# A change to a kernel

A Trainium2 kernel in raw Bass. Each change is traced through the code before it is run; then its result is given, and at the end why.

## The inputs

From the reference program:

~~~python
kernel_name = 'mk_conv_attn_hybrid_d2_conv_nchw256_r4_436eb7'
~~~

The reference program's inputs, by name, type and shape:

~~~text
x: float32 [16, 64, 16, 16]
L0_conv_W1: float32 [64, 64]
L0_conv_b1: float32 [64]
L0_conv_Wl: float32 [9, 256, 128]
L0_conv_bl: float32 [9, 128]
L0_conv_Wr: float32 [9, 256, 128]
L0_conv_Wf: float32 [128, 256]
L0_conv_bf: float32 [256]
L0_conv_W2: float32 [64, 64]
L0_conv_b2: float32 [64]
L1_attn_W_in: float32 [64, 256]
L1_attn_b_in: float32 [256]
L1_attn_W_conv: float32 [128, 128]
L1_attn_b_conv: float32 [128]
L1_attn_A_log: float32 [128, 16]
L1_attn_W_bc: float32 [128, 32]
L1_attn_b_bc: float32 [32]
L1_attn_W_dt: float32 [128, 128]
L1_attn_b_dt: float32 [128]
L1_attn_W_out: float32 [128, 64]
L1_attn_b_out: float32 [64]
L1_ffn_Wr: float32 [64, 8]
L1_ffn_br: float32 [8]
L1_ffn_ln_g: float32 [8, 64]
L1_ffn_ln_b: float32 [8, 64]
L1_ffn_W1: float32 [8, 64, 256]
L1_ffn_b1: float32 [8, 256]
L1_ffn_W2: float32 [8, 256, 64]
L1_ffn_b2: float32 [8, 64]
~~~

## The kernel

This version passes the check below. Parts that the changes do not touch are left out, as marked.

~~~python
import concourse.bass as bass
from concourse import mybir
from contextlib import ExitStack
B, D, HW = 16, 64, 256
HALF = B // 2
G = HALF
T = 2 * HW
HID, NODES, NE = 128, 64, 9
NODE = {"A": (0, 32), "B": (32, 48), "C": (48, 64)}
EDGES = [("A", "B"), ("B", "A"), ("A", "C"), ("C", "A"), ("B", "C"), ("C", "B"), ("A", "A"), ("B", "B"), ("C", "C")]
INNER, ST = 128, 16
BLK = INNER // ST
NBLK = INNER // BLK
SLOTS = NBLK // 2
CHUNKS = 4
BY_PE = (12, 13, 14, 15)
EXP_ORDER = (0, 1, 2, 3, 4, 5, 6, 7, 8, 12, 9, 10, 13, 11, 14, 15)
EXP, FH = 8, 256
KC = FH // 128
NROWS = EXP * KC + NE + 2 + 1 + 1 + 1 + EXP + 1 + EXP + EXP
EPS = 1e-5
R, _at = {}, 0
# ... lines 23 to 27 left out
SEMS = """ld_x0 ld_x1 ld_rows ld_wgn ld_wr ld_wl ld_wf ld_wssm ld_ffn ld_dup
# ... lines 29 to 33 left out
dtz_mm b_mm c_rep_mm sp_abs sp_exp sp_ln sp_relu cs dt u dt_out u_out dt_in0 dt_in1 dt_in2 dt_pe u_in0 u_in1 u_in2 u_in3 col0 aexp
bm scan cm ysum
yg po t1 cen2 sq2 var2 ln2 rs2 lnq rq tn xn2 xh2 xl2
lg m1 dd ex s1 ms1 o1 e2 m2 s2 s2r ms2 o2 den rden num wt wn vhi vlo wtr wtc wb_mm wb
f1 gl f2 me acc out_sem""".split()
def rep(ap, axis, n):
    v = ap.unsqueeze(axis)
    return v.broadcast_to([*v.shape[:axis], n, *v.shape[axis + 1:]])
def build(nc, x, cW1, cb1, Wl, bl, Wr, Wf, bf, cW2, cb2, W_in, b_in, W_conv, b_conv, A_log, W_bc, b_bc,
          W_dt, b_dt, W_out, b_out, fWr, fbr, ln_g, ln_b, W1, b1, W2, b2, out):
    fp32, f32r = mybir.dt.float32, mybir.dt.float32r
    ALU = mybir.AluOpType
    ACT = mybir.ActivationFunctionType
    AX = mybir.AxisListType.X
    dt_dram = nc.dram_tensor("dt_scratch", (2, BLK, NBLK, T), fp32, kind="Internal").ap()
    u_dram = nc.dram_tensor("u_scratch", (2, BLK, NBLK, T), fp32, kind="Internal").ap()
    ctx = ExitStack()
    with ctx:
        def sb(name, shape, dt=fp32):
            return ctx.enter_context(nc.sbuf_tensor(name, shape, dt))
        S = {n: ctx.enter_context(nc.semaphore(n)) for n in SEMS}
        def since(eng, name, count):
            if count <= 0:
                return
            eng.wait_ge(S[name], count)
        def so_far(g, ahead):
            return min(g + ahead, G)
# ... lines 61 to 80 left out
        selD = sb("selD", [128, len(BY_PE), 128])
# ... lines 82 to 100 left out
        Wrt = sb("Wrt", [128, 2, EXP])
        brs = sb("brs", [128, EXP])
# ... lines 103 to 114 left out
        dts = sb("dts", [128, 2, T])
# ... lines 116 to 118 left out
        RING = 8
# ... lines 120 to 125 left out
        tns = sb("tns", [128, HW])
        xnt2 = sb("xnt2", [64, T])
        X2 = sb("X2", [128, T], f32r)
        rt = sb("rt", [128, 12, 4, EXP])
        rv = sb("rv", [128, 8, 4])
        ones_r = sb("ones_r", [1, 128])
        vv = sb("vv", [128, 2, 2, 2, EXP])
        wT = sb("wT", [32, HW], f32r)
        wbs = sb("wbs", [128, EXP, HW])
        hb = sb("hb", [128, 4, T])
        mes = sb("mes", [128, 4, HW])
        acc = sb("accs", [128, 2, HW])
        def within(buf, at, shape):
            n = 1
            for d in shape:
                n *= d
            names = "abcd"[:len(shape)]
            view = buf[:, at:at + n]
            if len(shape) > 1:
                view = view.rearrange("p (" + " ".join(names) + ") -> p " + " ".join(names), **dict(zip(names[1:], shape[1:])))
            return view, at + n
# ... lines 147 to 151 left out
        Wrs_raw, at = within(buf0, 0, [NE, 2, HID])
        Wls, at = within(buf0, at, [NE, 2, HID])
        hT, at = within(buf0, at, [2, B, NODES])
        Wrsum, at = within(buf1, 0, [3, 2, HID])
        rT, at = within(buf1, at, [B, NODES])
        selWf, at = within(buf1[0:32], at, [EXP, 2, 64])
        Wfs, at = within(buf1, at, [HW])
        bfs, at = within(buf1, at, [HW])
        Wcv, at = within(buf1, at, [INNER])
        Asel, at = within(buf1, at, [ST, BLK])
        cb1s, at = within(buf1, at, [NODES])
        cW1bd, at = within(buf1, at, [2 * NODES])
        rows, at = within(buf1[0:NROWS], at, [128])
        assert at <= NBLK * T
        P = ctx.enter_context(nc.psum_tensor("P", [128, 8, 512], fp32))
        BB = 2
        XD, XA, XB, XC, YS = 3, 4, 5, 6, 7
# ... lines 169 to 171 left out
        gp = nc.gpsimd
        def node_edges(t):
            return [i for i, (_, d) in enumerate(EDGES) if d == t]
# ... lines 175 to 195 left out
        def sp_out(sp_, g, p):
            sp_.wait_ge(S["acc"], EXP * (g + 1))
            for h in range(2):
                sp_.dma_start(ov[h, :, g:g + 1, :], acc[64 * h:64 * h + 64, p:p + 1, :]).then_inc(S["out_sem"], 16)
# ... lines 200 to 215 left out
            def row(name, ap, off=0):
                sp_.dma_start(rows[R[name] + off:R[name] + off + ap.shape[0], 0:ap.shape[-1]], ap).then_inc(S["ld_rows"], 16)
# ... lines 218 to 246 left out
        def step_input(eng, by, g, p):
            eng.wait_ge(S["sp_ln"], g + 1)
            eng.wait_ge(S["sp_relu"], g + 1)
            since(eng, "dt_out", 16 * (g - 1))
            since(eng, "dt_pe", len(BY_PE) * (g - 1))
            by.tensor_tensor(dts[:, p, :], rl[:, :], sp[:, :], ALU.add).then_inc(S["dt"], 1)
            eng.wait_ge(S["dt"], g + 1)
            by.tensor_tensor(u[:, :], dts[:, p, :], xc[:, p, :], ALU.mult).then_inc(S["u"], 1)
        def pool_restart(eng, g, c):
            if 4 * c not in BY_PE:
                eng.wait_ge(S[f"dt_in{c}"], 16 * (g + 1))
            gp.memset(av[:, 4 * c:4 * c + 4, :].rearrange("p m (h f) -> p m h f", h=2)[:, :, :, 0:1], 0.0).then_inc(S["col0"], 1)
        def pool_slot(eng, g, p, n):
            eng.wait_ge(S["scan"], SLOTS * g + n + 1)
            if n == 0:
                eng.wait_ge(S["cs"], g + 1)
            at = (SLOTS * g + n) % RING
            gp.tensor_tensor(hs[:, at, :, :], hs[:, at, :, :],
                             rep(Cs[:, p, :], 1, 2), ALU.mult).then_inc(S["cm"], 1)
        def pool_acc(eng, g, p, e):
            eng.wait_ge(S["me"], EXP * g + e + 1)
            if e == 0:
                since(eng, "out_sem", 32 * g)
                prev = t1[:, p, :]
            else:
                eng.wait_ge(S["acc"], EXP * g + e)
                prev = acc[:, p, :]
            gp.tensor_tensor(acc[:, p, :], prev, mes[:, e % 4, :], ALU.add).then_inc(S["acc"], 1)
        def pool_router(eng, g):
            eng.wait_ge(S["o2"], g + 1)
            gp.tensor_tensor(rt[:, 9], rt[:, 8], rep(rv[:, 2], 2, EXP), ALU.mult).then_inc(S["num"], 1)
            eng.wait_ge(S["num"], g + 1)
            gp.tensor_tensor(rt[:, 10], rt[:, 9], rt[:, 4], ALU.add).then_inc(S["wt"], 1)
            eng.wait_ge(S["wt"], g + 1)
            eng.wait_ge(S["rden"], g + 1)
            gp.tensor_tensor(rt[:, 11], rt[:, 10], rep(rv[:, 5], 2, EXP), ALU.mult).then_inc(S["wn"], 1)
# ... lines 283 to 285 left out
            gp.tensor_copy(vv[:, :, :, 0, :].bitcast(f32r), w4).then_inc(S["vhi"], 1)
            eng.wait_ge(S["vhi"], g + 1)
            gp.tensor_tensor(vv[:, :, :, 1, :], w4, vv[:, :, :, 0, :], ALU.subtract).then_inc(S["vlo"], 1)
        @block.gpsimd
        def _(eng):
# ... lines 291 to 310 left out
            gp.affine_select(out=gsel[:, :], in_=gsel[:, :], compare_op=ALU.is_ge, fill=0.0, base=0,
                             pattern=[[-BLK, NBLK]], channel_multiplier=1).then_inc(S["k_sel"], 1)
            gp.affine_select(out=selWf[:, :, :, :], in_=selWf[:, :, :, :], compare_op=ALU.not_equal, fill=1.0, base=0,
                             pattern=[[-1, EXP], [-2 * EXP, 2], [0, 64]], channel_multiplier=1).then_inc(S["k_sel"], 1)
# ... lines 315 to 317 left out
            gp.affine_select(out=gsel[:, :], in_=gsel[:, :], compare_op=ALU.is_ge, fill=0.0, base=BLK - 1,
                             pattern=[[BLK, NBLK]], channel_multiplier=-1).then_inc(S["k_sel"], 1)
            gp.affine_select(out=selWf[:, :, :, :], in_=selWf[:, :, :, :], compare_op=ALU.not_equal, fill=1.0, base=-EXP,
                             pattern=[[-1, EXP], [-2 * EXP, 2], [0, 64]], channel_multiplier=1).then_inc(S["k_sel"], 1)
            gp.memset(epst[:, :], EPS).then_inc(S["k_misc"], 1)
            gp.memset(eps2t[:, :], EPS * EPS).then_inc(S["k_misc"], 1)
            gp.memset(onet[:, :], 1.0).then_inc(S["k_misc"], 1)
            gp.memset(ones_r[:, :], 1.0).then_inc(S["k_misc"], 1)
            for e in range(EXP):
                gp.memset(rank[:, :, e:e + 1], float(EXP - e)).then_inc(S["k_misc"], 1)
            eng.wait_ge(S["k_ident"], 1)
            gp.tensor_tensor(cen_m[:, :], ident[:, :], avg_m[:, :], ALU.subtract).then_inc(S["k_misc"], 1)
            for k, m in enumerate(BY_PE):
                gp.tensor_copy(selD[:, k, :].rearrange("p (s e) -> p s e", e=BLK),
                               rep(ident[:, BLK * m:BLK * m + BLK], 1, ST)).then_inc(S["k_seld"], 1)
            eng.wait_ge(S["ld_wr"], 32)
            for ti, t in enumerate("ABC"):
                e0, e1, e2 = node_edges(t)
                gp.tensor_tensor(Wrsum[:, ti], Wrs_raw[:, e0], Wrs_raw[:, e1], ALU.add).then_inc(S["wrs_ready"], 1)
            eng.wait_ge(S["wrs_ready"], 3)
            for ti, t in enumerate("ABC"):
                gp.tensor_tensor(Wrsum[:, ti], Wrsum[:, ti], Wrs_raw[:, node_edges(t)[2]], ALU.add).then_inc(S["wrs_ready"], 1)
            eng.wait_ge(S["ld_ffn"], 32)
            eng.wait_ge(S["cols_ev"], 1)
# ... lines 342 to 349 left out
            def body(i, p, nxt, nxt2, prev):
                q = 1 - p
                def weighted(lo):
                    if prev is not None:
                        for e in range(lo, lo + 2):
                            pool_acc(eng, prev, q, e)
                pool_slot(eng, i, p, 0)
                if nxt is not None:
                    step_input(eng, gp, nxt, q)
                pool_restart(eng, i, 2)
                pool_slot(eng, i, p, 1)
                if prev is not None:
                    pool_router(eng, prev)
                pool_slot(eng, i, p, 2)
                pool_slot(eng, i, p, 3)
                pool_slot(eng, i, p, 4)
                weighted(0)
                pool_slot(eng, i, p, 5)
                weighted(2)
                pool_slot(eng, i, p, 6)
                if nxt is not None and i > 0:
                    pool_restart(eng, nxt, 0)
                    pool_restart(eng, nxt, 1)
                weighted(4)
                pool_slot(eng, i, p, 7)
                if nxt is not None and i == 0:
                    pool_restart(eng, nxt, 0)
                    pool_restart(eng, nxt, 1)
                weighted(6)
# ... lines 379 to 383 left out
        def act_lnA1(eng, g, bank=XD):
            eng.wait_ge(S["cen1"], g + 1)
            since(eng, "var1", g)
            a_.activation(sq[:, :], P[:, bank, 0:HW], ACT.Square).then_inc(S["sq1"], 1)
        def act_lnA2(eng, g, bank=XD):
            eng.wait_ge(S["var1"], g + 1)
            since(eng, "xn1", g)
            a_.activation(rs[:, :], P[:, bank, HW:T], ACT.Ln, bias=epst[:, 0:1]).then_inc(S["ln1"], 1)
            eng.wait_ge(S["ln1"], g + 1)
            a_.activation(rs[:, :], rs[:, :], ACT.Exp, scale=-0.5).then_inc(S["rs1"], 1)
        def act_siluz(eng, g):
            eng.wait_ge(S["z_mm"], g + 1)
            since(eng, "c_rep_mm", g - 1)
            since(eng, "b_mm", g - 1)
            since(eng, "u", g - 1)
            a_.activation(xc[:, g % 2, :], P[:, XA, :], ACT.Silu, bias=bz[:, 0:1]).then_inc(S["xc"], 1)
        def act_silug(eng, g):
            eng.wait_ge(S["g_mm"], g + 1)
            since(eng, "yg", g - 2)
            a_.activation(sg[:, g % 3, :], P[:, XC, :], ACT.Silu, bias=cols[:, R["b_in"] + 1:R["b_in"] + 2]).then_inc(S["sg"], 1)
        def act_abs(eng, g):
            eng.wait_ge(S["dtz_mm"], g + 1)
            since(eng, "dt", g)
            a_.activation(sp[:, :], P[:, XA, :], ACT.Abs, bias=cols[:, R["b_dt"]:R["b_dt"] + 1]).then_inc(S["sp_abs"], 1)
        def act_softplus(eng, g):
            eng.wait_ge(S["sp_abs"], g + 1)
            a_.activation(sp[:, :], sp[:, :], ACT.Exp, scale=-1.0).then_inc(S["sp_exp"], 1)
            eng.wait_ge(S["sp_exp"], g + 1)
            a_.activation(sp[:, :], sp[:, :], ACT.Ln, bias=onet[:, 0:1]).then_inc(S["sp_ln"], 1)
        def act_c(eng, g, p):
            eng.wait_ge(S["c_rep_mm"], g + 1)
            since(eng, "cm", SLOTS * (g - 1))
            a_.activation(Cs[:, p, :], P[:, XC, :], ACT.Identity, bias=bbcol[:, 1:2]).then_inc(S["cs"], 1)
        def act_decay(eng, g, *blocks):
            for m in blocks:
                steps = av[:, m, :].rearrange("p (h f) -> p h f", h=2)[:, :, 1:HW]
                if m in BY_PE:
                    eng.wait_ge(S["dt_pe"], len(BY_PE) * g + BY_PE.index(m) + 1)
                    since(eng, "scan", SLOTS * (g - 1) + m // 2 + 1)
                    dt_of = P[:, YS if m == 14 else XA, :].rearrange("p (h f) -> p h f", h=2)[:, :, 1:HW]
                else:
                    if m % 4 == 0:
                        eng.wait_ge(S[f"dt_in{m // 4}"], 16 * (g + 1))
                    dt_of = steps
                a_.activation(steps, dt_of, ACT.Exp, scale=Aneg[:, m:m + 1]).then_inc(S["aexp"], 1)
        def act_lnF1(eng, g):
            eng.wait_ge(S["cen2"], g + 1)
            since(eng, "var2", g)
            a_.activation(sq2[:, :], P[:, XB, 0:HW], ACT.Square).then_inc(S["sq2"], 1)
        def act_lnF2(eng, g):
            eng.wait_ge(S["var2"], g + 1)
            since(eng, "tn", g)
            a_.activation(rs2[:, :], P[:, XB, HW:T], ACT.Ln, bias=epst[:, 0:1]).then_inc(S["ln2"], 1)
            since(eng, "xn2", 2 * g)
            a_.activation(rqs[:, :], P[:, XB, HW:T], ACT.Ln, scale=1.0 + EPS, bias=eps2t[:, 0:1]).then_inc(S["lnq"], 1)
            eng.wait_ge(S["ln2"], g + 1)
            a_.activation(rs2[:, :], rs2[:, :], ACT.Exp, scale=-0.5).then_inc(S["rs2"], 1)
            eng.wait_ge(S["lnq"], g + 1)
            a_.activation(rqs[:, :], rqs[:, :], ACT.Exp, scale=-0.5).then_inc(S["rq"], 1)
        def act_router(eng, g):
            eng.wait_ge(S["dd"], g + 1)
            a_.activation(rt[:, 2], rt[:, 1], ACT.Exp).then_inc(S["ex"], 1)
        def act_wt(eng, g):
            eng.wait_ge(S["wtr"], 2 * (g + 1))
            since(eng, "wb_mm", EXP * g)
            a_.activation(wT[:, :], P[0:32, XD, 0:HW], ACT.Copy).then_inc(S["wtc"], 1)
        def act_wb(eng, g, r):
            eng.wait_ge(S["wb_mm"], EXP * g + 2 * r + 2)
            if r == 0:
                since(eng, "me", EXP * g)
            a_.activation(wbs[:, 2 * r:2 * r + 2, :].rearrange("p e f -> p (e f)"), P[:, YS, :], ACT.Copy).then_inc(S["wb"], 1)
        def act_gelu(eng, g, p):
            for r in (2 * p, 2 * p + 1):
                eng.wait_ge(S["f1"], EXP * KC * g + r + 1)
                since(eng, "f2", EXP * KC * g + max(r - 3, 0))
                a_.activation(hb[:, r % 4, :], P[:, (XA, XB)[r % 2], :], ACT.Gelu, bias=b1c[:, r:r + 1]).then_inc(S["gl"], 1)
        @block.scalar
        def _(eng):
            for ap, src, sem in ((Wcv[:, :], W_conv, "ld_wssm"), (Als[:, :], A_log, "ld_wssm"), (Wins[0:64, :], W_in, "ld_wssm"),
                                 (Wins[64:128, :], W_in, "ld_wssm"), (Wbcs[:, :], W_bc, "ld_wssm"), (Wdts[:, :], W_dt, "ld_wssm"),
                                 *((Wouts[32 * q:32 * q + 32, :], W_out.rearrange("(c q e) n -> q c e n", c=4, q=4)[q], "ld_wssm") for q in range(4))):
                eng.dma_start(ap, src).then_inc(S[sem], 16)
            a_.preload_act_table_set("natural_log_exp_and_others")
            eng.wait_ge(S["k_misc"], 5)
            eng.wait_ge(S["gn_var"], 1)
            a_.activation(gvar[:, :], P[:, 0, 2 * HALF:3 * HALF], ACT.Ln, bias=epst[:, 0:1]).then_inc(S["gn_ln"], 1)
            eng.wait_ge(S["gn_ln"], 1)
            a_.activation(grs[:, :], gvar[:, :], ACT.Exp, scale=-0.5).then_inc(S["gn_rs"], 1)
            eng.wait_ge(S["prep1"], 4)
            eng.wait_ge(S["wmt_ev"], 2)
            a_.activation(Aexp[:, :], P[:, 7, 192:192 + NBLK], ACT.Exp).then_inc(S["a_exp"], 1)
            eng.wait_ge(S["ffn_g"], 1)
            a_.activation(W1H[:, :, :], W1g[:, :, :], ACT.Copy).then_inc(S["ffn_h"], 1)
# ... lines 477 to 479 left out
                a_.activation(part, part, ACT.Relu, scale=1.0 / 3.0).then_inc(S["r_ready"], 1)
            def body(i, p, nxt, nxt2, prev):
                q = 1 - p
                if nxt2 is not None:
                    act_lnA1(eng, nxt2)
                act_decay(eng, i, 4, 5)
                if nxt2 is not None:
                    act_lnA2(eng, nxt2)
                act_decay(eng, i, 6, 7)
                if prev is not None:
                    act_lnF1(eng, prev)
                act_decay(eng, i, 8, 12)
                if prev is not None:
                    act_lnF2(eng, prev)
                if nxt is not None:
                    act_c(eng, nxt, q)
                act_decay(eng, i, 9, 10, 13)
                if prev is not None:
                    act_router(eng, prev)
                act_decay(eng, i, 11, 14, 15)
                if prev is not None:
                    a_.preload_act_table_set("gelu_and_others")
                    for n in range(EXP):
                        act_gelu(eng, prev, n)
                        if n == 1:
                            act_wt(eng, prev)
                        if n in range(2, 6):
                            act_wb(eng, prev, n - 2)
                if nxt2 is not None:
                    a_.preload_act_table_set("silu_and_others")
                    act_siluz(eng, nxt2)
                    act_silug(eng, nxt2)
                a_.preload_act_table_set("natural_log_exp_and_others")
                if nxt is not None:
                    act_decay(eng, nxt, 0, 1)
                if nxt2 is not None:
                    act_abs(eng, nxt2)
                    act_softplus(eng, nxt2)
                if nxt is not None:
                    act_decay(eng, nxt, 2, 3)
# ... lines 520 to 542 left out
            a_.preload_act_table_set("gelu_and_others")
            for n in range(EXP):
                act_gelu(eng, G - 1, n)
                if n == 1:
                    act_wt(eng, G - 1)
                if n in range(2, 6):
                    act_wb(eng, G - 1, n - 2)
        ring = P[:, 0:2, :]
        def dve_slot(eng, g, n):
            c = n // 2
            if n == 0:
                eng.wait_ge(S["b_mm"], g + 1)
            if n % 2 == 0:
                eng.wait_ge(S[f"u_in{c}"], 16 * (g + 1))
            since(eng, "scan", SLOTS * g + n)
            v.scalar_tensor_tensor(out=ring, in0=rep(P[:, BB, :], 1, 2), scalar=bbcol[:, 0:1], in1=ub[:, 2 * n:2 * n + 2, :],
                                   op0=ALU.add, op1=ALU.mult).then_inc(S["bm"], 1)
            eng.wait_ge(S["bm"], SLOTS * g + n + 1)
            eng.wait_ge(S["aexp"], NBLK * g + max(EXP_ORDER.index(2 * n), EXP_ORDER.index(2 * n + 1)) + 1)
            if n % 2 == 0:
                eng.wait_ge(S["col0"], 1 if 2 * n in BY_PE else (CHUNKS - 1) * g + c + 2)
            since(eng, "ysum", 4 * g + n // 2 + 1 - RING // 2)
            v.tensor_tensor_scan(hs[:, (SLOTS * g + n) % RING].rearrange("p a t -> p (a t)"), av[:, 2 * n:2 * n + 2, :].rearrange("p a t -> p (a t)"),
                                 ring.rearrange("p a t -> p (a t)"), 0.0, ALU.mult, ALU.add).then_inc(S["scan"], 1)
        def dve_xn(eng, g, bank=XD):
            eng.wait_ge(S["rs1"], g + 1)
            since(eng, "g_mm", g)
            v.tensor_tensor(xnt[:, :], P[:, bank, 0:HW], rs[:, :], ALU.mult).then_inc(S["xn1"], 1)
        def dve_relu(eng, g):
            bdt = cols[:, R["b_dt"]:R["b_dt"] + 1]
            eng.wait_ge(S["sp_abs"], g + 1)
            since(eng, "u_out", 16 * g)
            v.tensor_scalar(rl[:, :], P[:, XA, :], bdt, 0.0, ALU.add, ALU.max).then_inc(S["sp_relu"], 1)
        def dve_gate(eng, g):
            eng.wait_ge(S["ysum"], 4 * (g + 1))
            eng.wait_ge(S["sg"], g + 1)
            since(eng, "po", g)
            v.tensor_tensor(ygs[:, :], P[:, YS, :], sg[:, g % 3, :], ALU.mult).then_inc(S["yg"], 1)
        def dve_t1(eng, g, p):
            eng.wait_ge(S["po"], g + 1)
            v.scalar_tensor_tensor(out=t1[:, p, :], in0=P[:, XC, 0:HW], scalar=cols[:, R["b_out"]:R["b_out"] + 1],
                                   in1=res[:, slice(g * HW, g * HW + HW)], op0=ALU.add, op1=ALU.add).then_inc(S["t1"], 1)
        def dve_lnF(eng, g):
            eng.wait_ge(S["rs2"], g + 1)
            since(eng, "lg", 2 * g)
            v.tensor_tensor(tns[:, :], P[:, XB, 0:HW], rs2[:, :], ALU.mult).then_inc(S["tn"], 1)
        def dve_xn2(eng, g):
            eng.wait_ge(S["rq"], g + 1)
            since(eng, "xl2", g)
            for h in range(2):
                q = slice(64 * h, 64 * h + 64)
                v.tensor_tensor(xnt2[:, HW * h:HW * h + HW], P[q, XB, 0:HW], rqs[q, :], ALU.mult).then_inc(S["xn2"], 1)
            eng.wait_ge(S["xn2"], 2 * (g + 1))
            since(eng, "f1", EXP * KC * g)
            v.tensor_copy(X2[0:64, :], xnt2[:, :]).then_inc(S["xh2"], 1)
            eng.wait_ge(S["xh2"], g + 1)
            v.tensor_tensor(X2[64:128, :], xnt2[:, :], X2[0:64, :], ALU.subtract).then_inc(S["xl2"], 1)
        def dve_router1(eng, g):
            logits = P[:, YS, 0:4 * EXP].rearrange("p (c e) -> p c e", e=EXP)
            eng.wait_ge(S["lg"], 2 * (g + 1))
            v.tensor_reduce(rv[:, 0], logits, AX, ALU.max).then_inc(S["m1"], 1)
            eng.wait_ge(S["m1"], g + 1)
            since(eng, "ex", g)
            v.tensor_tensor(rt[:, 1], logits, rep(rv[:, 0], 2, EXP), ALU.subtract).then_inc(S["dd"], 1)
        def dve_router2(eng, g):
            bc = lambda k: rep(rv[:, k], 2, EXP)
            eng.wait_ge(S["ex"], g + 1)
            since(eng, "wn", g)
            v.scalar_tensor_tensor(out=rt[:, 3], in0=rt[:, 2], scalar=1.0, in1=rank[:, :, :], op0=ALU.is_ge, op1=ALU.mult).then_inc(S["s1"], 1)
            eng.wait_ge(S["s1"], g + 1)
            v.tensor_reduce(rv[:, 1], rt[:, 3], AX, ALU.max).then_inc(S["ms1"], 1)
            eng.wait_ge(S["ms1"], g + 1)
            v.tensor_tensor(rt[:, 4], rt[:, 3], bc(1), ALU.is_equal).then_inc(S["o1"], 1)
            eng.wait_ge(S["o1"], g + 1)
            v.scalar_tensor_tensor(out=rt[:, 5], in0=rt[:, 4], scalar=-2.0, in1=rt[:, 2], op0=ALU.mult, op1=ALU.add).then_inc(S["e2"], 1)
            eng.wait_ge(S["e2"], g + 1)
            v.tensor_reduce(rv[:, 2], rt[:, 5], AX, ALU.max).then_inc(S["m2"], 1)
            eng.wait_ge(S["m2"], g + 1)
            v.tensor_tensor(rt[:, 6], rt[:, 5], bc(2), ALU.is_equal).then_inc(S["s2"], 1)
            v.tensor_scalar(rv[:, 4], rv[:, 2], 1.0, None, ALU.add).then_inc(S["den"], 1)
            eng.wait_ge(S["s2"], g + 1)
            v.tensor_tensor(rt[:, 7], rt[:, 6], rank[:, :, :], ALU.mult).then_inc(S["s2r"], 1)
            eng.wait_ge(S["den"], g + 1)
            v.reciprocal(rv[:, 5], rv[:, 4]).then_inc(S["rden"], 1)
            eng.wait_ge(S["s2r"], g + 1)
            v.tensor_reduce(rv[:, 3], rt[:, 7], AX, ALU.max).then_inc(S["ms2"], 1)
            eng.wait_ge(S["ms2"], g + 1)
            v.tensor_tensor(rt[:, 8], rt[:, 7], bc(3), ALU.is_equal).then_inc(S["o2"], 1)
        def dve_expert(eng, g, e):
            if e % 2 == 0:
                eng.wait_ge(S["f2"], EXP * KC * g + 2 * KC * (e // 2 + 1))
                eng.wait_ge(S["wb"], EXP // 2 * g + e // 2 + 1)
            since(eng, "acc", EXP * g + max(e - 3, 0))
            v.scalar_tensor_tensor(out=mes[:, e % 4, :], in0=P[:, (XC, XD)[e // 2 % 2], HW * (e % 2):HW * (e % 2) + HW],
                                   scalar=cols[:, R["b2"] + e:R["b2"] + e + 1], in1=wbs[:, e, :],
                                   op0=ALU.add, op1=ALU.mult).then_inc(S["me"], 1)
        @block.vector
        def _(eng):
# ... lines 641 to 665 left out
            def features(fh):
                for c in range(2):
                    eng.wait_ge(S["ht_mm"], 2 * fh + c + 1)
                    v.tensor_tensor(hT[:, fh].rearrange("p (h b) n -> p b h n", h=2)[:, 4 * c:4 * c + 4],
                                    P[:, 2 * fh + c, :].rearrange("p (b h n) -> p b h n", h=2, n=NODES),
                                    rep(rep(cb1s[:, :], 1, 2), 1, 4), ALU.add).then_inc(S["ht_ev"], 1)
# ... lines 672 to 729 left out
            def outputs(c):
                eng.wait_ge(S["out_mm"], c + 1)
                v.tensor_tensor(gn[:, 2 * c:2 * c + 2, :], P[:, c, :].rearrange("p (b f) -> p b f", f=HW),
                                rep(bfs[:, :], 1, 2), ALU.add).then_inc(S["out_ev"], 1)
            def residual(c):
                eng.wait_ge(S["y_mm"], c + 1)
                v.scalar_tensor_tensor(out=res[:, 512 * c:512 * c + 512], in0=P[:, 4 + c, :], scalar=cols[:, R["cb2"]:R["cb2"] + 1],
                                       in1=res[:, 512 * c:512 * c + 512], op0=ALU.add, op1=ALU.add).then_inc(S["res_ready"], 1)
            outputs(0)
            outputs(1)
# ... lines 740 to 745 left out
            def body(i, p, nxt, nxt2, prev):
                q = 1 - p
                def experts(lo):
                    if prev is not None:
                        dve_expert(eng, prev, lo)
                        dve_expert(eng, prev, lo + 1)
                dve_slot(eng, i, 0)
                if prev is not None:
                    dve_gate(eng, prev)
                if nxt is not None:
                    dve_relu(eng, nxt)
                if prev is not None:
                    dve_t1(eng, prev, q)
                dve_slot(eng, i, 1)
                if prev is not None:
                    dve_lnF(eng, prev)
                if nxt2 is not None:
                    dve_xn(eng, nxt2)
                if prev is not None:
                    dve_router1(eng, prev)
                    dve_xn2(eng, prev)
                if prev is not None:
                    dve_router2(eng, prev)
                dve_slot(eng, i, 2)
                dve_slot(eng, i, 3)
                dve_slot(eng, i, 4)
                experts(0)
                dve_slot(eng, i, 5)
                experts(2)
                dve_slot(eng, i, 6)
                experts(4)
                dve_slot(eng, i, 7)
                experts(6)
# ... lines 779 to 794 left out
        def pe_sum(eng, g, k):
            eng.wait_ge(S["cm"], SLOTS * g + 2 * k + 2)
            if k == 0:
                since(eng, "yg", g)
                eng.wait_ge(S["aexp"], NBLK * g + EXP_ORDER.index(14) + 1)
                since(eng, "wb", EXP // 2 * min(g, G - 1))
            for q in range(4):
                n = 2 * k + q // 2
                last = pe.matmul(P[32 * q:32 * q + 32, YS, :], selS[:, k, :], hs[:, (SLOTS * g + n) % RING, q % 2, :],
                                 start=(k == 0), stop=(k == 3))
            last.then_inc(S["ysum"], 1)
        def pe_cenA(eng, g, bank=XD):
            since(eng, "me", EXP * (g - 3))
            pe.matmul(P[:, bank, 0:HW], cen_m[:, :], res[:, slice(g * HW, g * HW + HW)], start=True, stop=True).then_inc(S["cen1"], 1)
        def pe_varA(eng, g, bank=XD):
            eng.wait_ge(S["sq1"], g + 1)
            pe.matmul(P[:, bank, HW:T], avg_m[:, :], sq[:, :], start=True, stop=True).then_inc(S["var1"], 1)
        def pe_projz(eng, g):
            eng.wait_ge(S["xn1"], g + 1)
            since(eng, "sp_relu", g)
            since(eng, "aexp", NBLK * (g - 1))
            since(eng, "gl", EXP * KC * (g - 2) - 1)
            for h in range(2):
                last = pe.matmul(P[:, XA, HW * h:HW * h + HW], Wzs[:, h, :], xnt[:, :], start=True, stop=True)
            last.then_inc(S["z_mm"], 1)
        def pe_projg(eng, g):
            since(eng, "cs", g)
            since(eng, "me", EXP * (g - 2) - 2)
            for h in range(2):
                last = pe.matmul(P[:, XC, HW * h:HW * h + HW], Wgs[:, h, :], xnt[:, :], start=True, stop=True)
            last.then_inc(S["g_mm"], 1)
        def pe_dtz(eng, g):
            eng.wait_ge(S["xc"], g + 1)
            pe.matmul(P[:, XA, :], Wdts[:, :], xc[:, g % 2, :], start=True, stop=True).then_inc(S["dtz_mm"], 1)
        def pe_b(eng, g):
            eng.wait_ge(S["xc"], g + 1)
            since(eng, "bm", SLOTS * g)
            pe.matmul(P[:, BB, :], Wrep[:, 0].rearrange("p s e -> p (s e)"), xc[:, g % 2, :], start=True, stop=True).then_inc(S["b_mm"], 1)
        def pe_c(eng, g):
            eng.wait_ge(S["sg"], g + 1)
            since(eng, "t1", g - 1)
            pe.matmul(P[:, XC, :], Wrep[:, 1].rearrange("p s e -> p (s e)"), xc[:, g % 2, :], start=True, stop=True).then_inc(S["c_rep_mm"], 1)
        def pe_po(eng, g):
            eng.wait_ge(S["yg"], g + 1)
            since(eng, "me", EXP * g)
            eng.wait_ge(S["sg"], so_far(g, 3))
            for h in range(2):
                last = pe.matmul(P[64 * h:64 * h + 64, XC, 0:HW], Wouts[:, :], ygs[:, HW * h:HW * h + HW], start=True, stop=True)
            last.then_inc(S["po"], 1)
        def pe_cenF(eng, g, p):
            eng.wait_ge(S["t1"], g + 1)
            since(eng, "gl", EXP * KC * g)
            pe.matmul(P[:, XB, 0:HW], cen_m[:, :], t1[:, p, :], start=True, stop=True).then_inc(S["cen2"], 1)
        def pe_varF(eng, g):
            eng.wait_ge(S["sq2"], g + 1)
            pe.matmul(P[:, XB, HW:T], avg_m[:, :], sq2[:, :], start=True, stop=True).then_inc(S["var2"], 1)
        def pe_spread(eng, g, m):
            eng.wait_ge(S["dt"], g + 1)
            if m == BY_PE[0]:
                eng.wait_ge(S["sp_relu"], so_far(g, 2))
            elif m == 14:
                since(eng, "dd", g)
            else:
                eng.wait_ge(S["aexp"], NBLK * g + EXP_ORDER.index(m - 1 if m == 13 else m - 2) + 1)
            pe.matmul(P[:, YS if m == 14 else XA, :], selD[:, m - BY_PE[0], :], dts[:, g % 2, :],
                      start=True, stop=True).then_inc(S["dt_pe"], 1)
        def pe_router(eng, g):
            eng.wait_ge(S["tn"], g + 1)
            for q in range(2):
                at = P[:, YS, 2 * EXP * q:2 * EXP * q + 2 * EXP]
                pe.matmul(at, tns[:, 128 * q:128 * q + 128], Wrt[:, :, :].rearrange("p h e -> p (h e)"), start=True, stop=False)
                pe.matmul(at, ones_r[:, :], rep(brs[0:1, :], 1, 2), start=False, stop=True).then_inc(S["lg"], 1)
        def pe_wt(eng, g):
            eng.wait_ge(S["vlo"], g + 1)
            eng.wait_ge(S["xn1"], so_far(g, 4))
            since(eng, "me", EXP * g)
            for q in range(2):
                pe.transpose(P[0:32, XD, 128 * q:128 * q + 128], vv[:, q].rearrange("p h r e -> p (h r e)"), ident[:, :]).then_inc(S["wtr"], 1)
        def pe_wb(eng, g, r):
            if r == 0:
                eng.wait_ge(S["wtc"], g + 1)
            else:
                eng.wait_ge(S["wb"], EXP // 2 * g + r)
            for e in (2 * r, 2 * r + 1):
                pe.matmul(P[:, YS, HW * (e % 2):HW * (e % 2) + HW], selW[:, e, :], wT[:, :],
                          start=True, stop=True).then_inc(S["wb_mm"], 1)
        def pe_f1(eng, g, r):
            e, k = r // KC, r % KC
            if r == 0:
                eng.wait_ge(S["xl2"], g + 1)
                eng.wait_ge(S["sp_relu"], so_far(g, 2))
                eng.wait_ge(S["aexp"], NBLK * so_far(g, 2))
            if r >= 2:
                eng.wait_ge(S["gl"], EXP * KC * g + r - 1)
            bank = (XA, XB)[r % 2]
            pe.matmul(P[:, bank, :], W1H[:, e, 128 * k:128 * k + 128], X2[:, :], start=True, stop=False)
            pe.matmul(P[:, bank, :], W1L[:, e, 128 * k:128 * k + 128], X2[:, :], start=False, stop=True).then_inc(S["f1"], 1)
        def pe_f2(eng, g, r):
            e, k = r // KC, r % KC
            eng.wait_ge(S["gl"], EXP * KC * g + r + 1)
            pair = r // (2 * KC)
            if r == 0:
                eng.wait_ge(S["cs"], so_far(g, 2))
            if r == 2 * KC:
                eng.wait_ge(S["wtc"], g + 1)
            if r % (2 * KC) == 0 and pair >= 2:
                eng.wait_ge(S["me"], EXP * g + 2 * (pair - 1))
# ... lines 902 to 904 left out
            last.then_inc(S["f2"], 1)
        def pe_pair(eng, g, p):
            if p < EXP:
                pe_f1(eng, g, 2 * p)
                pe_f1(eng, g, 2 * p + 1)
            if p > 0:
                pe_f2(eng, g, 2 * p - 2)
                pe_f2(eng, g, 2 * p - 1)
        def pe_warm(eng, n, bank=YS):
            for _ in range(n):
                pe.matmul(P[:, bank, :], W1H[:, 0, 0:128], W1H[:, 0:2, :].rearrange("p e f -> p (e f)"), start=True, stop=True)
        @block.tensor
        def _(eng):
# ... lines 918 to 924 left out
            def features(fh):
                for b in range(HALF):
                    if fh == 0:
                        eng.wait_ge(S["gn_out"], b + 1)
                    last = pe.matmul(P[:, 2 * fh + b // 4, 128 * (b % 4):128 * (b % 4) + 128], gn[:, b, 128 * fh:128 * fh + 128],
                                     cW1bd[:, :], start=True, stop=True)
                    if b % 4 == 3:
                        last.then_inc(S["ht_mm"], 1)
# ... lines 933 to 965 left out
            def outputs(c):
                eng.wait_ge(S["r_ready"], c // 2 + 1)
                for b in range(2 * c, 2 * c + 2):
                    for h in range(2):
                        last = pe.matmul(P[64 * h:64 * h + 64, c, HW * (b % 2):HW * (b % 2) + HW], rT[:, HALF * h + b, :], Wfs[:, :],
                                         start=True, stop=True)
                last.then_inc(S["out_mm"], 1)
            def mixed(c):
                eng.wait_ge(S["out_ev"], c + 1)
                pe.matmul(P[:, 4 + c, :], cW2bd[:, :], gn[:, 2 * c:2 * c + 2, :].rearrange("p b f -> p (b f)"), start=True, stop=True).then_inc(S["y_mm"], 1)
            outputs(0)
            outputs(1)
# ... lines 978 to 982 left out
            outputs(2)
            mixed(1)
            outputs(3)
            eng.wait_ge(S["k_misc"], 15)
            eng.wait_ge(S["res_ready"], 1)
            pe_cenA(eng, 0, XA)
            mixed(2)
# ... lines 990 to 1006 left out
            pe_projz(eng, 1)
            pe_projg(eng, 1)
            pe_dtz(eng, 1)
            pe_cenA(eng, 2)
            eng.wait_ge(S["k_selu"], 4)
            eng.wait_ge(S["k_seld"], len(BY_PE))
            def body(i, p, nxt, nxt2, prev):
                q = 1 - p
                if nxt2 is not None:
                    pe_varA(eng, nxt2)
                if prev is not None:
                    pe_po(eng, prev)
                    pe_warm(eng, 2)
                    pe_cenF(eng, prev, q)
                if nxt is not None:
                    pe_c(eng, nxt)
                pe_spread(eng, i, 12)
                if prev is not None:
                    pe_varF(eng, prev)
                    pe_warm(eng, 4)
                    pe_router(eng, prev)
                pe_spread(eng, i, 13)
                if prev is not None:
                    eng.wait_ge(S["dd"], prev + 1)
                    pe_warm(eng, 4)
                pe_spread(eng, i, 14)
                pe_spread(eng, i, 15)
                if prev is not None:
                    pe_pair(eng, prev, 0)
                    pe_warm(eng, 6)
                    pe_pair(eng, prev, 1)
                    pe_wt(eng, prev)
                    for n in range(2, 6):
                        pe_pair(eng, prev, n)
                        pe_wb(eng, prev, n - 2)
                    for n in range(6, 8):
                        pe_pair(eng, prev, n)
                if nxt2 is not None:
                    pe_projz(eng, nxt2)
                    pe_projg(eng, nxt2)
                if prev is not None:
                    pe_pair(eng, prev, 8)
                pe_sum(eng, i, 0)
                pe_sum(eng, i, 1)
                if nxt2 is not None:
                    pe_dtz(eng, nxt2)
                if nxt is not None:
                    pe_b(eng, nxt)
                pe_sum(eng, i, 2)
                if i + 3 < G:
                    pe_cenA(eng, i + 3)
                if prev is not None:
                    pe_warm(eng, 4, XB)
                pe_sum(eng, i, 3)
            for i in range(G):
                if i == 1:
                    eng.wait_ge(S["k_selw"], 1)
# ... lines 1064 to 1071 left out
            pe_varF(eng, G - 1)
            pe_warm(eng, 6)
            pe_router(eng, G - 1)
            eng.wait_ge(S["dd"], G)
            pe_warm(eng, 8)
            pe_pair(eng, G - 1, 0)
            pe_warm(eng, 4)
            pe_pair(eng, G - 1, 1)
            pe_wt(eng, G - 1)
            for n in range(2, 6):
                pe_pair(eng, G - 1, n)
                pe_wb(eng, G - 1, n - 2)
            for n in range(6, 9):
                pe_pair(eng, G - 1, n)
_INS = [('x', 'x'), ('L0_conv_W1', 'cW1'), ('L0_conv_b1', 'cb1'), ('L0_conv_Wl', 'Wl'), ('L0_conv_bl', 'bl'),
        ('L0_conv_Wr', 'Wr'), ('L0_conv_Wf', 'Wf'), ('L0_conv_bf', 'bf'), ('L0_conv_W2', 'cW2'), ('L0_conv_b2', 'cb2'),
# ... lines 1088 to 1092 left out
def kernel(**inputs):
# ... lines 1094 to 1099 left out
    for name, short in _INS:
        a = _np.ascontiguousarray(inputs[name])
        arrays[f"in_{name}"] = a
        args[short] = nc.dram_tensor(f"in_{name}", a.shape, _mybir.dt.from_np(a.dtype), kind="ExternalInput").ap()
    args["out"] = nc.dram_tensor("out_0", (B, D, 16, 16), _mybir.dt.float32, kind="ExternalOutput").ap()
# ... lines 1105 to 1108 left out
~~~

## The check

Each version is built for the chip and then run in the instruction-level simulator with its race detector on. The run must end, and the outputs must be finite and agree with the reference within bounds. A version can fail by a data race, a semaphore race, a deadlock, NaN or inf, wrong values, a read of memory that it has not written, or a refusal by the build. The simulator fills memory that was never written with NaN and refuses most reads of bytes that still belong to an earlier tile.

## Change 1, to the kernel above

~~~diff
--- before.py
+++ after.py
@@ -14,7 +14,7 @@
 SLOTS = NBLK // 2
 CHUNKS = 4
 BY_PE = (12, 13, 14, 15)
-EXP_ORDER = (0, 1, 2, 3, 4, 5, 6, 7, 8, 12, 9, 10, 13, 11, 14, 15)
+EXP_ORDER = (0, 1, 2, 3, 4, 5, 6, 7, 8, 9, 10, 12, 13, 11, 14, 15)
 EXP, FH = 8, 256
 KC = FH // 128
 NROWS = EXP * KC + NE + 2 + 1 + 1 + 1 + EXP + 1 + EXP + EXP
@@ -34,7 +34,7 @@
 dtz_mm b_mm c_rep_mm sp_abs sp_exp sp_ln sp_relu cs dt u dt_out u_out dt_in0 dt_in1 dt_in2 dt_pe u_in0 u_in1 u_in2 u_in3 col0 aexp
 bm scan cm ysum
 yg po t1 cen2 sq2 var2 ln2 rs2 lnq rq tn xn2 xh2 xl2
-lg m1 dd ex s1 ms1 o1 e2 m2 s2 s2r ms2 o2 den rden num wt wn vhi vlo wtr wtc wb_mm wb
+lg lgb m1 dd ex s1 ms1 o1 e2 m2 s2 s2r ms2 o2 den rden num wt wn vhi vlo wtr wtc wb_mm wb
 f1 gl f2 me acc out_sem""".split()
 def rep(ap, axis, n):
     v = ap.unsqueeze(axis)
@@ -128,7 +128,6 @@
         X2 = sb("X2", [128, T], f32r)
         rt = sb("rt", [128, 12, 4, EXP])
         rv = sb("rv", [128, 8, 4])
-        ones_r = sb("ones_r", [1, 128])
         vv = sb("vv", [128, 2, 2, 2, EXP])
         wT = sb("wT", [32, HW], f32r)
         wbs = sb("wbs", [128, EXP, HW])
@@ -322,7 +321,6 @@
             gp.memset(epst[:, :], EPS).then_inc(S["k_misc"], 1)
             gp.memset(eps2t[:, :], EPS * EPS).then_inc(S["k_misc"], 1)
             gp.memset(onet[:, :], 1.0).then_inc(S["k_misc"], 1)
-            gp.memset(ones_r[:, :], 1.0).then_inc(S["k_misc"], 1)
             for e in range(EXP):
                 gp.memset(rank[:, :, e:e + 1], float(EXP - e)).then_inc(S["k_misc"], 1)
             eng.wait_ge(S["k_ident"], 1)
@@ -420,7 +418,7 @@
                 if m in BY_PE:
                     eng.wait_ge(S["dt_pe"], len(BY_PE) * g + BY_PE.index(m) + 1)
                     since(eng, "scan", SLOTS * (g - 1) + m // 2 + 1)
-                    dt_of = P[:, YS if m == 14 else XA, :].rearrange("p (h f) -> p h f", h=2)[:, :, 1:HW]
+                    dt_of = P[:, (YS, XA)[m % 2], :].rearrange("p (h f) -> p h f", h=2)[:, :, 1:HW]
                 else:
                     if m % 4 == 0:
                         eng.wait_ge(S[f"dt_in{m // 4}"], 16 * (g + 1))
@@ -464,7 +462,7 @@
                                  *((Wouts[32 * q:32 * q + 32, :], W_out.rearrange("(c q e) n -> q c e n", c=4, q=4)[q], "ld_wssm") for q in range(4))):
                 eng.dma_start(ap, src).then_inc(S[sem], 16)
             a_.preload_act_table_set("natural_log_exp_and_others")
-            eng.wait_ge(S["k_misc"], 5)
+            eng.wait_ge(S["k_misc"], 4)
             eng.wait_ge(S["gn_var"], 1)
             a_.activation(gvar[:, :], P[:, 0, 2 * HALF:3 * HALF], ACT.Ln, bias=epst[:, 0:1]).then_inc(S["gn_ln"], 1)
             eng.wait_ge(S["gn_ln"], 1)
@@ -480,31 +478,31 @@
                 a_.activation(part, part, ACT.Relu, scale=1.0 / 3.0).then_inc(S["r_ready"], 1)
             def body(i, p, nxt, nxt2, prev):
                 q = 1 - p
-                if nxt2 is not None:
-                    act_lnA1(eng, nxt2)
-                act_decay(eng, i, 4, 5)
-                if nxt2 is not None:
-                    act_lnA2(eng, nxt2)
-                act_decay(eng, i, 6, 7)
+                act_decay(eng, i, 4, 5, 6, 7, 8, 9)
                 if prev is not None:
                     act_lnF1(eng, prev)
-                act_decay(eng, i, 8, 12)
+                act_decay(eng, i, 10)
                 if prev is not None:
                     act_lnF2(eng, prev)
                 if nxt is not None:
                     act_c(eng, nxt, q)
-                act_decay(eng, i, 9, 10, 13)
+                act_decay(eng, i, 12)
+                if nxt2 is not None:
+                    act_lnA1(eng, nxt2)
+                act_decay(eng, i, 13, 11)
+                if nxt2 is not None:
+                    act_lnA2(eng, nxt2)
                 if prev is not None:
                     act_router(eng, prev)
-                act_decay(eng, i, 11, 14, 15)
+                act_decay(eng, i, 14, 15)
                 if prev is not None:
                     a_.preload_act_table_set("gelu_and_others")
                     for n in range(EXP):
                         act_gelu(eng, prev, n)
-                        if n == 1:
+                        if n == 0:
                             act_wt(eng, prev)
-                        if n in range(2, 6):
-                            act_wb(eng, prev, n - 2)
+                        if n in range(1, 5):
+                            act_wb(eng, prev, n - 1)
                 if nxt2 is not None:
                     a_.preload_act_table_set("silu_and_others")
                     act_siluz(eng, nxt2)
@@ -543,10 +541,10 @@
             a_.preload_act_table_set("gelu_and_others")
             for n in range(EXP):
                 act_gelu(eng, G - 1, n)
-                if n == 1:
+                if n == 0:
                     act_wt(eng, G - 1)
-                if n in range(2, 6):
-                    act_wb(eng, G - 1, n - 2)
+                if n in range(1, 5):
+                    act_wb(eng, G - 1, n - 1)
         ring = P[:, 0:2, :]
         def dve_slot(eng, g, n):
             c = n // 2
@@ -598,12 +596,14 @@
             eng.wait_ge(S["xh2"], g + 1)
             v.tensor_tensor(X2[64:128, :], xnt2[:, :], X2[0:64, :], ALU.subtract).then_inc(S["xl2"], 1)
         def dve_router1(eng, g):
-            logits = P[:, YS, 0:4 * EXP].rearrange("p (c e) -> p c e", e=EXP)
             eng.wait_ge(S["lg"], 2 * (g + 1))
-            v.tensor_reduce(rv[:, 0], logits, AX, ALU.max).then_inc(S["m1"], 1)
+            v.tensor_tensor(rt[:, 0], P[:, XC, 0:4 * EXP].rearrange("p (c e) -> p c e", e=EXP),
+                            rep(brs[:, :], 1, 4), ALU.add).then_inc(S["lgb"], 1)
+            eng.wait_ge(S["lgb"], g + 1)
+            v.tensor_reduce(rv[:, 0], rt[:, 0], AX, ALU.max).then_inc(S["m1"], 1)
             eng.wait_ge(S["m1"], g + 1)
             since(eng, "ex", g)
-            v.tensor_tensor(rt[:, 1], logits, rep(rv[:, 0], 2, EXP), ALU.subtract).then_inc(S["dd"], 1)
+            v.tensor_tensor(rt[:, 1], rt[:, 0], rep(rv[:, 0], 2, EXP), ALU.subtract).then_inc(S["dd"], 1)
         def dve_router2(eng, g):
             bc = lambda k: rep(rv[:, k], 2, EXP)
             eng.wait_ge(S["ex"], g + 1)
@@ -750,20 +750,18 @@
                         dve_expert(eng, prev, lo)
                         dve_expert(eng, prev, lo + 1)
                 dve_slot(eng, i, 0)
-                if prev is not None:
-                    dve_gate(eng, prev)
                 if nxt is not None:
                     dve_relu(eng, nxt)
                 if prev is not None:
+                    dve_gate(eng, prev)
                     dve_t1(eng, prev, q)
                 dve_slot(eng, i, 1)
                 if prev is not None:
                     dve_lnF(eng, prev)
+                    dve_xn2(eng, prev)
+                    dve_router1(eng, prev)
                 if nxt2 is not None:
                     dve_xn(eng, nxt2)
-                if prev is not None:
-                    dve_router1(eng, prev)
-                    dve_xn2(eng, prev)
                 if prev is not None:
                     dve_router2(eng, prev)
                 dve_slot(eng, i, 2)
@@ -850,20 +848,20 @@
             pe.matmul(P[:, XB, HW:T], avg_m[:, :], sq2[:, :], start=True, stop=True).then_inc(S["var2"], 1)
         def pe_spread(eng, g, m):
             eng.wait_ge(S["dt"], g + 1)
-            if m == BY_PE[0]:
+            if m == 12:
+                since(eng, "yg", g)
+            elif m == 13:
                 eng.wait_ge(S["sp_relu"], so_far(g, 2))
-            elif m == 14:
-                since(eng, "dd", g)
             else:
-                eng.wait_ge(S["aexp"], NBLK * g + EXP_ORDER.index(m - 1 if m == 13 else m - 2) + 1)
-            pe.matmul(P[:, YS if m == 14 else XA, :], selD[:, m - BY_PE[0], :], dts[:, g % 2, :],
+                eng.wait_ge(S["aexp"], NBLK * g + EXP_ORDER.index(m - 2) + 1)
+            pe.matmul(P[:, (YS, XA)[m % 2], :], selD[:, m - BY_PE[0], :], dts[:, g % 2, :],
                       start=True, stop=True).then_inc(S["dt_pe"], 1)
         def pe_router(eng, g):
             eng.wait_ge(S["tn"], g + 1)
+            eng.wait_ge(S["cs"], so_far(g, 3))
             for q in range(2):
-                at = P[:, YS, 2 * EXP * q:2 * EXP * q + 2 * EXP]
-                pe.matmul(at, tns[:, 128 * q:128 * q + 128], Wrt[:, :, :].rearrange("p h e -> p (h e)"), start=True, stop=False)
-                pe.matmul(at, ones_r[:, :], rep(brs[0:1, :], 1, 2), start=False, stop=True).then_inc(S["lg"], 1)
+                pe.matmul(P[:, XC, 2 * EXP * q:2 * EXP * q + 2 * EXP], tns[:, 128 * q:128 * q + 128],
+                          Wrt[:, :, :].rearrange("p h e -> p (h e)"), start=True, stop=True).then_inc(S["lg"], 1)
         def pe_wt(eng, g):
             eng.wait_ge(S["vlo"], g + 1)
             eng.wait_ge(S["xn1"], so_far(g, 4))
@@ -894,7 +892,7 @@
             eng.wait_ge(S["gl"], EXP * KC * g + r + 1)
             pair = r // (2 * KC)
             if r == 0:
-                eng.wait_ge(S["cs"], so_far(g, 2))
+                eng.wait_ge(S["lgb"], g + 1)
             if r == 2 * KC:
                 eng.wait_ge(S["wtc"], g + 1)
             if r % (2 * KC) == 0 and pair >= 2:
@@ -983,7 +981,7 @@
             outputs(2)
             mixed(1)
             outputs(3)
-            eng.wait_ge(S["k_misc"], 15)
+            eng.wait_ge(S["k_misc"], 14)
             eng.wait_ge(S["res_ready"], 1)
             pe_cenA(eng, 0, XA)
             mixed(2)
@@ -1007,57 +1005,51 @@
             pe_projz(eng, 1)
             pe_projg(eng, 1)
             pe_dtz(eng, 1)
-            pe_cenA(eng, 2)
             eng.wait_ge(S["k_selu"], 4)
             eng.wait_ge(S["k_seld"], len(BY_PE))
             def body(i, p, nxt, nxt2, prev):
                 q = 1 - p
+                if prev is not None:
+                    pe_po(eng, prev)
+                pe_spread(eng, i, 12)
+                if prev is not None:
+                    pe_cenF(eng, prev, q)
+                    eng.wait_ge(S["sp_relu"], so_far(i, 2))
+                    pe_warm(eng, 2, XA)
+                    pe_varF(eng, prev)
+                if nxt is not None:
+                    pe_c(eng, nxt)
+                pe_spread(eng, i, 13)
+                if nxt2 is not None:
+                    pe_cenA(eng, nxt2)
+                if prev is not None:
+                    pe_router(eng, prev)
+                pe_spread(eng, i, 14)
                 if nxt2 is not None:
                     pe_varA(eng, nxt2)
-                if prev is not None:
-                    pe_po(eng, prev)
-                    pe_warm(eng, 2)
-                    pe_cenF(eng, prev, q)
-                if nxt is not None:
-                    pe_c(eng, nxt)
-                pe_spread(eng, i, 12)
-                if prev is not None:
-                    pe_varF(eng, prev)
-                    pe_warm(eng, 4)
-                    pe_router(eng, prev)
-                pe_spread(eng, i, 13)
-                if prev is not None:
-                    eng.wait_ge(S["dd"], prev + 1)
-                    pe_warm(eng, 4)
-                pe_spread(eng, i, 14)
                 pe_spread(eng, i, 15)
                 if prev is not None:
+                    eng.wait_ge(S["xl2"], prev + 1)
+                    pe_warm(eng, 4, XB)
                     pe_pair(eng, prev, 0)
-                    pe_warm(eng, 6)
-                    pe_pair(eng, prev, 1)
                     pe_wt(eng, prev)
-                    for n in range(2, 6):
+                    pe_warm(eng, 3)
+                    for n in range(1, 5):
                         pe_pair(eng, prev, n)
-                        pe_wb(eng, prev, n - 2)
-                    for n in range(6, 8):
+                        pe_wb(eng, prev, n - 1)
+                    for n in range(5, 8):
                         pe_pair(eng, prev, n)
                 if nxt2 is not None:
                     pe_projz(eng, nxt2)
                     pe_projg(eng, nxt2)
                 if prev is not None:
                     pe_pair(eng, prev, 8)
-                pe_sum(eng, i, 0)
-                pe_sum(eng, i, 1)
+                if nxt is not None:
+                    pe_b(eng, nxt)
                 if nxt2 is not None:
                     pe_dtz(eng, nxt2)
-                if nxt is not None:
-                    pe_b(eng, nxt)
-                pe_sum(eng, i, 2)
-                if i + 3 < G:
-                    pe_cenA(eng, i + 3)
-                if prev is not None:
-                    pe_warm(eng, 4, XB)
-                pe_sum(eng, i, 3)
+                for k in range(4):
+                    pe_sum(eng, i, k)
             for i in range(G):
                 if i == 1:
                     eng.wait_ge(S["k_selw"], 1)
@@ -1072,16 +1064,14 @@
             pe_varF(eng, G - 1)
             pe_warm(eng, 6)
             pe_router(eng, G - 1)
-            eng.wait_ge(S["dd"], G)
             pe_warm(eng, 8)
             pe_pair(eng, G - 1, 0)
+            pe_wt(eng, G - 1)
             pe_warm(eng, 4)
-            pe_pair(eng, G - 1, 1)
-            pe_wt(eng, G - 1)
-            for n in range(2, 6):
+            for n in range(1, 5):
                 pe_pair(eng, G - 1, n)
-                pe_wb(eng, G - 1, n - 2)
-            for n in range(6, 9):
+                pe_wb(eng, G - 1, n - 1)
+            for n in range(5, 9):
                 pe_pair(eng, G - 1, n)
 _INS = [('x', 'x'), ('L0_conv_W1', 'cW1'), ('L0_conv_b1', 'cb1'), ('L0_conv_Wl', 'Wl'), ('L0_conv_bl', 'bl'),
         ('L0_conv_Wr', 'Wr'), ('L0_conv_Wf', 'Wf'), ('L0_conv_bf', 'bf'), ('L0_conv_W2', 'cW2'), ('L0_conv_b2', 'cb2'),
~~~

### Trace

1. Hunks in order.
- `EXP_ORDER` becomes 0..10, 12, 13, 11, 14, 15.
- Semaphore `lgb` is added. `ones_r` and its memset go, and the `k_misc` waits drop from 5 to 4 and from 15 to 14.
- Decay 12 moves to YS, so 12/14 use YS and 13/15 use XA.
- The ACT body is reordered. `act_wt` and `act_wb` move one pair earlier, in the tail also.
- `dve_router1` adds `brs` into `rt[:, 0]` from logits in XC. DVE runs relu before gate and xn2 before router1.
- `pe_spread` gets new guards. `pe_router` writes XC after a `cs` wait. `pe_f2` at r=0 waits on `lgb`.
- The PE prologue loses `pe_cenA(eng, 2)`. The PE body and tail are reordered, with warm-ups on XA, XB and YS.

2. `k_misc`. The printed increments were 4 memsets + 8 rank + 1 cen_m = 13 of 15, so two are unseen. With those two first, a wait of 4 covers `epst` and `eps2t`; with them last, it covers more. The first ACT use needs only `epst`. Is `onet` covered? `act_softplus` follows `cen1`, which PE raises only after `k_misc` 14. The same chain covers `rank`. This closes.

3. `EXP_ORDER` against ACT. Blocks 0,1,2,3 are issued in the previous body, then 4..9, 10, 12, 13, 11, 14, 15. This matches the tuple, so every `aexp` index stays true.

4. YS, middle trip i=3 (prev=2). `pe_po` waits `yg`≥3, so the gate has read YS; spread 12 repeats `since(eng, "yg", g)`. Spread 14 waits `aexp` ≥ 48+11+1=60, which is decay 12 done. `pe_warm(eng, 3)` on YS comes after `pe_f1` r=0 waited `aexp`≥64, so decay 14 has read. `pe_wb` follows on PE. `pe_sum` k=0 waits `wb`≥12, all four wb copies of prev=2. Closed for i≥1.

5. YS at i=0. `since(eng, "yg", 0)` does not wait, so spread 12 needs only `dt`≥1 and PE order. Bank 7 was used earlier by `Aexp` and by `residual(3)` (`P[:, 4 + c, :]`). The old spread 12 waited `sp_relu`≥2 before the YS spread followed. Could `residual(3)` still be reading? `pe_projz(1)` waits `xn1`≥2, so every DVE instruction ahead of `dve_xn(1)` has finished. The prologue also writes banks 4 and 6 with projz and projg, which needs residuals 0 and 2 read first. Where `residual(3)` stands lies in left-out lines (740-745, 990-1006), so this stays a small open risk.

6. XA, i=3. The old reader is abs/relu of group 4. `eng.wait_ge(S["sp_relu"], so_far(i, 2))` asks 5, which is relu(4), and relu itself waited `sp_abs`. The warm-up and spread 13 follow. Spread 15 waits `aexp`≥48+13, decay 13 done. At i=7 no projz ran in body 6; its `pe_pair(8)` waited `gl` through r=15, and f1 waited all decays of group 6. Closed.

7. XC, i=3. po(2) is read by t1; `pe_c(4)` waits `t1`≥3. `act_c(4)` raises `cs` to 5, and `pe_router(2)` waits `so_far(2,3)`=5. Logits are then written; DVE's add raises `lgb` to 3, which f2 r=0 requires before XC is overwritten. `projg(5)` waits `me`≥22, experts 4 and 5 of group 2. At i=7 there is no c, `cs`≥8 already holds, and `tn` implies t1 has read. In the tail, `tn` implies the same. The two q matmuls use columns 0:16 and 16:32 with no accumulation, so the bits that a second start clears do not matter.

8. XD, i=3. `pe_cenA(5)` waits `me`≥16, group 1 fully read, and `xn1` of 4 was waited by projz(4). varA waits `sq1`. `pe_wt(2)` waits `xn1`≥6, i.e. xn(5). f2 at r=4 waits `wtc`. With `cenA(2)` moved into body 0, projz(1) has already waited `xn1`≥2. Closed.

9. XB. `pe_warm(eng, 4, XB)` waits `xl2`≥prev+1. xn2 precedes xl2, it waited `rq`, and tn precedes it on DVE. All XB readers are done.

10. Deadlock, body 3. PE po needs gate; DVE does slot 0, relu(4) (its `sp_abs` came in the previous body), gate, t1. cenF releases lnF1 after decays 4..9, which need only dt DMAs. varF releases lnF2. `pe_c` has no need of ACT work in this body, so `act_c` proceeds, then decay 12. lnA1 needs cenA, which follows spread 13, which needs relu. The router needs `tn` and `cs`, both earlier on ACT. Spread 14 needs decay 12, before lnA1. varA needs sq1; lnA2 needs varA after decays 13 and 11. rs1 frees xn(5); router1 already has `lg`, so `dd`, `ex` and router2 follow. No cycle.

11. Expert half. ACT gelu 0 needs f1 0 and 1; `act_wt` needs `vlo` from Pool, which needs o2 and slot 1. PE pair 1 then gives f1 2, 3 and f2 0, 1, and wb(0) follows `wtc`. ACT gelu 1, wb(0), gelu 2 match PE pair 2, wb(1) with `wb`≥4g+1. `pe_b(4)` before the sums waits `bm`≥32: slot 7 of group 3 follows experts(4), whose f2 was issued earlier. Slot 7 needs `ysum`≥4i only, so no sum of body i is needed. dtz(5) waits `xc`, produced after projz. Closed.

12. `rt[:, 0]` add: one PSUM input and one SBUF input, shape [128,4,8] with `rep(brs,1,4)`. The Trainium skill's PSUM page allows at most one PSUM tensor input on VectorE, so this is legal. `m1` waits `lgb`; the next group's overwrite follows `ex`, which waited `dd`. Are all 128 partitions of `brs` written? The tile is [128, EXP] but only row 0 was used before; its writer is left out. This remains the second open risk.

13. DVE against ACT on one bank: gate has read YS before spread 12, and router1 reads XC after `cs`. By the skill's PSUM page, reads colliding on a bank also err; none is found unordered.

14. Tail: `pe_warm(8)` on YS no longer needs `dd`, since logits are in XC. `act_wt` at n=0 and wb at n=1..4 match `pe_wt` after pair 0. Closed.

15. No fault is established. The riskiest new access is logits in XC, closed by `eng.wait_ge(S["lgb"], g + 1)` in `pe_f2`. What remains is the unseen fill of `brs` and the place of `residual(3)`. The forecast is a pass.

Verdict before the run: it passes the check (chance of passing: 83 in 100).

### Result

The version passed the check. It also gave the right result on a Trainium2 chip.

## Why change 1 passed

A near version failed with a data race:

~~~text
PsumBankConflict: PSUM bank conflict (core 0): PE WRITE(P) and the earlier Activation READ(P) both use PSUM bank 6, partitions 0-31, and nothing orders them: the earlier instruction is Activation instruction #75 and engine PE is only synchronized with Activation instructions through #73.
Prior Instruction I-983 : ACT Activation wait:S[cm]>=8 out=[dt.float32@Cs_set:[[1024, 128], [1, 512]]] in=[dt.float32@P_set+3072:[[4096, 128], [1, 512]], dt.float32@bbcol_set+1:[[2, 128], [1, 1]], 1, 0] func=ActivationFunctionType.Identity  update:S[cs]++1
[cut]
~~~

From that version to this one:

~~~diff
--- before.py
+++ after.py
@@ -859,5 +859,5 @@
         def pe_router(eng, g):
             eng.wait_ge(S["tn"], g + 1)
-            eng.wait_ge(S["cs"], so_far(g, 2))
+            eng.wait_ge(S["cs"], so_far(g, 3))
             for q in range(2):
                 pe.matmul(P[:, XC, 2 * EXP * q:2 * EXP * q + 2 * EXP], tns[:, 128 * q:128 * q + 128],
~~~

The easiest break was bank 6 (`XC = 6`). The change moves the router's logits there, where `pe_c(nxt)` has just put C and `act_c(nxt)` must still read it into `Cs`. In a body, `pe_router(prev)` follows `pe_c(nxt)`, and nxt = prev + 2. The read of group g + 2 raises `cs` to g + 3, so `so_far(g, 3)` is the exact count; the cap at 8 is met by `act_c(7)`.

The near version waited for `so_far(g, 2)`, the read of the previous C. Its message names an Activation Identity with `S[cm]>=8` reading bank 6. `SLOTS * (g - 1)` = 8 gives `act_c(2)`, in body 1, where `pe_router(0)` waited only for `cs` ≥ 2 instead of 3. The PE write is cut from the message; it is likely that router matmul.

The rule comes from the message: a bank and quadrant shared by two engines needs an order. The Trainium skill's PSUM page adds that a matmul meeting a ScalarE read on one bank and quadrant raises an error on the chip. The near version on a chip: not run.

The original kernel's `pe_f2` also used `so_far(g, 2)` on XC. There its `gl` wait covered the read, since `act_c` runs before the gelus on ScalarE, whose queue the skill page calls strict FIFO.

The trace in hindsight. The forecast was right. Step 7 decided it: `cs` reaches 5 by `act_c(4)` and `pe_router(2)` asks 5, the line in which the near version differs. Two clauses of step 10 are false, though its conclusion holds. `tn` is not on ACT: DVE raises it in `dve_lnF`, after ACT's `rs2`. And `pe_c` does depend on ACT work of its body, since it stands on PE behind `pe_varF`, which waits for `sq2` from `act_lnF1`; that comes before `act_c` on ACT, so there is still no cycle. Step 15 ranks the later side of the same bank first, `lgb` before `pe_f2`; the near run failed on the earlier side, which step 7 had closed.

Steps 5 and 12 left doubts on left-out lines. The passing run shows no conflict from `residual(3)` on bank 7 and no unwritten read of `brs` in the simulator; the separate chip run gave the right result. Steps 2 and 14 also rest partly on left-out lines.

To carry over. When a result moves into a PSUM bank that another engine reads in the same loop body, recount the semaphore value of the last read issued before the new write, using the group index that read carries (here prev + 2, so a count of g + 3).
